# A change to a kernel

A Trainium2 kernel in raw Bass. Each change is traced through the code before it is run; then its result is given, and at the end why.

## The inputs

From the reference program:

~~~python
kernel_name = 'mk_vit_tower_postln_d4_tok_img1024_r4_c03c64'
~~~

The reference program's inputs, by name, type and shape:

~~~text
x: float32 [32, 3, 128, 128]
L0_tok_W: float32 [256, 768]
L0_tok_b: float32 [256]
L0_attn_qkv_w: float32 [768, 256]
L0_attn_q_norm_w: float32 [16]
L0_attn_q_norm_b: float32 [16]
L0_attn_k_norm_w: float32 [16]
L0_attn_k_norm_b: float32 [16]
L0_attn_proj_w: float32 [256, 256]
L0_attn_proj_b: float32 [256]
L0_ffn_norm_scale: float32 [256]
L0_ffn_w_router: float32 [8, 256]
L0_ffn_w_up: float32 [8, 1408, 256]
L0_ffn_w_down: float32 [8, 256, 704]
L1_attn_Wq: float32 [256, 256]
L1_attn_Wk: float32 [256, 256]
L1_attn_Wv: float32 [256, 256]
L1_attn_Wo: float32 [256, 256]
L1_attn_Wbet: float32 [256, 16]
L1_attn_Wf: float32 [256, 16]
L1_attn_norm_w: float32 [256]
L1_ffn_W_r: float32 [256, 256]
L1_ffn_W_k: float32 [256, 256]
L1_ffn_W_v: float32 [256, 256]
L1_ffn_mu_r: float32 [256]
L1_ffn_mu_k: float32 [256]
L2_attn_w_qkv: float32 [768, 256]
L2_attn_w_out: float32 [256, 256]
L2_ffn_controller: float32 [256, 16, 4]
L2_ffn_f1: float32 [256, 16, 4, 64]
L2_ffn_f2: float32 [16, 4, 64, 256]
L2_ffn_bias: float32 [16, 4, 64]
L3_attn_W: float32 [256, 256]
L3_attn_b: float32 [256]
L3_ffn_weight_int8: int8 [256, 256]
L3_ffn_weight_scale: float32 [256, 1]
L3_ffn_bias: float32 [256]
~~~

## The kernel

This version passes the check below. Parts that the changes do not touch are left out, as marked.

~~~python
from contextlib import ExitStack
import concourse.bass as bass
from concourse import mybir
ALU = mybir.AluOpType
ACT = mybir.ActivationFunctionType
AX = mybir.AxisListType
F32 = mybir.dt.float32
BF16 = mybir.dt.bfloat16
I32 = mybir.dt.int32
U32 = mybir.dt.uint32
I8 = mybir.dt.int8
P = 128
D = 256
DC = D // P
IMAGES = 32
TOK = 64
# ... lines 17 to 20 left out
HD = D // HEADS
# ... lines 22 to 34 left out
GROUP = 16
GPT = P // GROUP
CG = 4
MAGIC = 12582912.0
class Tally:
    def __init__(self, eng, sem, turn=0, per=0):
        self.eng, self.sem, self.base, self.n = eng, sem, turn * per, 0
    def mark(self, ins):
        ins.then_inc(self.sem, 1)
        self.n += 1
    def settle(self):
        self.eng.wait_ge(self.sem, self.base + self.n)
def starts_free(eng, sem, n):
    eng.sem_inc(sem, n)
def bcast(ap, axis, n):
    ap = ap.unsqueeze(axis)
    shape = [int(s) for s in ap.shape]
    shape[axis] = n
    return ap.to_broadcast(shape)
# ... lines 54 to 68 left out
        pe.matmul(out, ident, ident, start=True, stop=True, skip_group_check=True)
def transposes(pe, out, src, ident, chunks):
    for c in range(chunks):
        ins = pe.transpose(out[:, c, :], src[:, c * P:(c + 1) * P], ident)
    return ins
def attention_pe(pe, sem, turn, p, s, B, ident, ident_bf, mask, maskT, stage):
# ... lines 75 to 80 left out
    if stage in ("scores_a", "scores_b", "shifted_a", "shifted_b"):
        half = stage[-1] == "b"
# ... lines 83 to 119 left out
def attention_act(act, sem, turn, p, s, B, stage, scale):
# ... lines 121 to 129 left out
    if stage in ("exp_a", "exp_b"):
        half = stage == "exp_b"
# ... lines 132 to 140 left out
    if stage == "of":
        act.wait_ge(sem("of_made"), v)
        act.copy(s["of"].rearrange("p c n -> p (c n)"), B[2][:, 0:D]).then_inc(sem("of_copied"), 1)
def attention_dve(dve, sem, turn, p, s, B, tally, stage):
    v = turn * PAIR + p + 1
    if stage == "max":
        neg = heads(s["q_ext"])[:, :, HD].rearrange("p (c r) -> p r c", r=HR)
        for half in range(2):
            dve.wait_ge(sem("scores_made"), turn * 4 + 2 * half + p + 1)
# ... lines 150 to 154 left out
    if stage == "divide":
        dve.wait_ge(sem("o_made"), v)
# ... lines 157 to 164 left out
def score_matmuls(pe, S, QT, KT, masks=None):
# ... lines 166 to 168 left out
    for hf in range(DC):
        for r in range(HR):
            rows = slice(SLOT * r, SLOT * (r + 1))
            for i in range(2):
                at = slice(i * TOK, (i + 1) * TOK)
# ... lines 174 to 179 left out
        ins = pe.transpose(out[:, c * P:(c + 1) * P], probs[:, c * P:(c + 1) * P], ident)
    return ins
def weigh_values(pe, out, PT, VB):
    for c in range(CHUNKS):
        for i in range(2):
            at = slice(i * TOK, (i + 1) * TOK)
# ... lines 186 to 189 left out
def value_matmuls(pe, out, xT, w_v):
    for i in range(2):
        at = slice(i * TOK, (i + 1) * TOK)
# ... lines 193 to 210 left out
        banks = ctx.enter_context(nc.psum_tensor("banks", [P, 8, 512], F32))
        H = sb("H", [P, T, D])
        ident = sb("ident", [P, P])
# ... lines 214 to 235 left out
def rsqrt_pool(pool, sem_in, value, ap, half, sem_out):
    pool.wait_ge(sem_in, value)
    pool.tensor_tensor(ap, ap, half, ALU.pow).then_inc(sem_out, 1)
def embed_and_first_attention(nc, io, banks, H, ident, minus_half, loaded, scores_all, top, which, xn_rows, fetch_constants, first_constants):
    with ExitStack() as ctx:
        def sb(name, shape, dt=F32):
            return ctx.enter_context(nc.sbuf_tensor(name, shape, dt))
        sem = Sems(nc, ctx, "a")
# ... lines 244 to 282 left out
        S = banks[:, 0:4, :]
# ... lines 284 to 287 left out
        X = banks[:, 4, 0:D]
# ... lines 289 to 294 left out
        def halves(ap):
# ... lines 296 to 307 left out
        with nc.Block() as block:
# ... lines 309 to 353 left out
            def _(pe):
# ... lines 355 to 369 left out
                def turn_out(t):
                    pe.wait_ge(sem("o_divided"), t + 1)
                    transposes(pe, halves(OT), o[:, :], ident[:, :], DC).then_inc(sem("oT_made"), 1)
                def turn_h(t):
                    pe.wait_ge(sem("h_made"), t + 1)
                    transposes(pe, halves(HTB), H[:, t, :], ident[:, :], DC).then_inc(sem("hT_made"), 1)
# ... lines 376 to 380 left out
                def scores(t):
                    pe.wait_ge(sem("qT_copied"), t + 1)
                    pe.wait_ge(sem("kT_copied"), t + 1)
                    score_matmuls(pe, S, QT, KT).then_inc(sem("scored"), 1)
# ... lines 385 to 399 left out
                def turn_xn(t):
                    pe.wait_ge(sem("xn_made"), t + 1)
                    pe.wait_ge(sem("hT_copied"), min(t + 4, T))
                    transposes(pe, halves(XNT), xn_all[:, t, :], ident[:, :], DC).then_inc(sem("xnT_made"), 1)
# ... lines 404 to 431 left out
                def attend(t):
# ... lines 433 to 435 left out
                    weigh_values(pe, O, PT, VB[t % 2]).then_inc(sem("o_made"), 1)
# ... lines 437 to 456 left out
            def _(act):
                def copy_oT(t):
                    act.wait_ge(sem("oT_made"), t + 1)
                    act.copy(oT[:, :, :], halves(OT)).then_inc(sem("oT_copied"), 1)
                def copy_hT(t):
# ... lines 462 to 464 left out
                    act.copy(hT[:, :, :], halves(HTB)).then_inc(sem("hT_copied"), 1)
# ... lines 466 to 470 left out
                def exponent(t):
                    act.wait_ge(sem("shifted"), t + 1)
                    act.activation(probs[:, :], probs[:, :], ACT.Exp, scale=HD ** -0.5).then_inc(sem("probs"), 1)
                def head_guess(t):
# ... lines 475 to 480 left out
                    act.activation(guess[:, :], log_var[:, :], ACT.Exp, scale=-0.5).then_inc(sem("head_guess"), 1)
                def copy_v(t):
# ... lines 483 to 485 left out
                    else:
                        act.wait_ge(sem("o_made"), t - 1)
                    for e in range(2):
                        at = slice(e * TOK, (e + 1) * TOK)
# ... lines 490 to 492 left out
                def copy_xnT(t):
                    act.wait_ge(sem("xnT_made"), t + 1)
                    act.copy(xnT[:, :, :], halves(XNT)).then_inc(sem("xnT_copied"), 1)
                def copy_PT(t):
                    act.wait_ge(sem("PT_made"), t + 1)
                    act.copy(PT[:, 0:4, :].rearrange("p c n -> p (c n)"), PTB[:, 0:4 * P]).then_inc(sem("PT_low"), 1)
                def copy_qk(t):
                    act.wait_ge(sem("qkT_made"), t + 1)
                    act.activation(QT[:, :, :], halves(QKT[:, 0:D]), ACT.Identity, bias=head_w[:, 1:2],
                                   scale=head_w[:, 0:1]).then_inc(sem("qT_copied"), 1)
# ... lines 503 to 518 left out
            def _(dve):
                def embedded(t):
                    dve.wait_ge(sem("embedded"), t + 1)
                    dve.tensor_tensor(H[:, t, :], X, b_tok[:, :], ALU.add).then_inc(sem("h_made"), 1)
# ... lines 523 to 541 left out
                def head_sums(t):
# ... lines 543 to 545 left out
                    dve.tensor_reduce(hs[:, :], per_head(sq[:, :]), AX.X, ALU.add).then_inc(sem("head_sum"), 1)
# ... lines 547 to 577 left out
                def divide(t):
                    dve.wait_ge(sem("o_made"), t + 1)
# ... lines 580 to 615 left out
                dve.tensor_reduce(w_mean[:, :, :], heads, AX.X, ALU.add).then_inc(sem("w_sums"), 1)
# ... lines 617 to 635 left out
LOT = PAIRS // 4
# ... lines 637 to 646 left out
def expert_layer(nc, ctx, sem, io, banks, ident, const, const_in, scores_all, top, which, gate, xn_rows, token_rows,
# ... lines 648 to 659 left out
    both = sb("both", [P, T, E], BF16)
# ... lines 661 to 796 left out
    def scalar(act):
        def copy_rows(j):
# ... lines 799 to 801 left out
            act.copy(rowsT[j % 2][:, :, :].rearrange("p c n -> p (c n)"), XT).then_inc(sem("rowsT_copied"), 1)
# ... lines 803 to 874 left out
    def name_rows(dve, tally):
        tally.mark(dve.tensor_scalar(slot_at[:, :], slot[:, :], WHOLE, WHOLE, ALU.add, ALU.subtract))
        tally.settle()
        tally.mark(dve.scalar_tensor_tensor(out=row[:, :], in0=slot[:, :], scalar=MIDDLE, in1=slot_at[:, :], op0=ALU.add,
                                            op1=ALU.subtract))
# ... lines 880 to 885 left out
        for i in range(4):
            at = slice(i * LOT, (i + 1) * LOT)
# ... lines 888 to 937 left out
def vit_rest(nc, io, banks, H, ident, ident_bf, minus_half, const, const_in, scores_all, top, which, gate, xn_rows,
# ... lines 939 to 942 left out
    with ExitStack() as ctx:
        def sb(name, shape, dt=F32):
            return ctx.enter_context(nc.sbuf_tensor(name, shape, dt))
        sem = Sems(nc, ctx, "f")
# ... lines 947 to 980 left out
        with ExitStack() as work:
            work_sem = Sems(nc, work, "m")
            front = delta_front_buffers(nc, work)
# ... lines 984 to 987 left out
            delta = delta_layer(nc, work_sem, io, banks, H, ident, minus_half, token_rows, gate, chains, rates, front,
                                delta_chain_buffers(nc, work), experts["all_sent"],
                                [sem(f"stored_o{g}") for g in range(CG)], first_load(0), first_load(1),
# ... lines 991 to 1023 left out
                sp.dma_start(f1[g][:, :, :, :], io["f1"][g]).then_inc(f_in[g], 16)
                sp.dma_start(f2[g][:, :, :], io["f2"][g]).then_inc(f_in[g], 16)
        def next_o(sp, t):
            sp.wait_ge(sem(f"stored_o{2 * t // (IMAGES // CG)}"), 16)
            load_o(sp, t)
        middle_layers(nc, io, banks, H, ident, ident_bf, minus_half, keep, perm_t, sel, weights, next_o,
# ... lines 1030 to 1040 stand in the diff
        return ctx.enter_context(nc.sbuf_tensor(name, shape, dt))
    ng = IMAGES // CG * TOK
    return {"w": sb("w_delta", [P, DC, 3 * D]), "w_rate": sb("w_rate", [P, DC, 2 * HEADS]), "ys": sb("ys", [P, YS, 2, D]),
            "stats": [sb(f"stats_d{p}", [P, 6]) for p in range(2)], "agg": sb("agg_d", [P, T, 2]),
            "shift": sb("shift_d", [P, T]),
            "xT": [sb(f"xT_d{p}", [P, DC, ng]) for p in range(2)], "made": sb("made", [P, 6, ng]),
            "rate_made": sb("rate_made", [P, P])}
def delta_chain_buffers(nc, ctx):
    def sb(name, shape, dt=F32):
        return ctx.enter_context(nc.sbuf_tensor(name, shape, dt))
    b = {n: sb(f"chain_{n}", [P, CG, HD, TOK]) for n in "qkvo"}
    b.update({n: sb(n, [P, TOK, CG, HD]) for n in ("ka", "kb", "q_by_time")})
    b["rate"] = sb("rate", [P, CG, 2, TOK])
    b.update({n: sb(n, [P, CG, TOK]) for n in ("n2", "rn", "rn_tmp")})
# ... lines 1055 to 1057 left out
def delta_layer(nc, sem, io, banks, H, ident, minus_half, token_rows, gate, chains, rates, front, chain, all_sent,
                stored_o, first_loads, next_loads, prepare):
    IG = IMAGES // CG
    NT = IG * TOK // P
    w, w_rate, rate_made = (front[n] for n in ("w", "w_rate", "rate_made"))
    zeros = front["ys"][:, 0, :, :].rearrange("p k d -> p (k d)")
    stats, agg, shift, xT = (front[n] for n in ("stats", "agg", "shift", "xT"))
    ys = [front["ys"][:, p, :, :] for p in range(YS)]
    made_all = front["made"]
    made = [made_all[:, m, :] for m in range(6)]
    q, k, v, o = (chain[n] for n in "qkvo")
    ka, kb, qt = (chain[n] for n in ("ka", "kb", "q_by_time"))
    rate, n2, rn, tmp, f, small = (chain[n] for n in ("rate", "n2", "rn", "rn_tmp", "f", "small"))
# ... lines 1071 to 1091 stand in the diff
    def o_n2(n):
        return banks[:, 6, CG * CUTS[n]:CG * CUTS[n + 1]].rearrange("p (g t) -> p g t", g=CG)
    def chunk_squares(n):
        return squares[:, :, 0:CG * (CUTS[n + 1] - CUTS[n])]
    def turned_bank(t):
        return banks[:, t % 2, 0:D].rearrange("p (c n) -> p c n", c=DC)
    def rate_bank():
        return banks[:, 1, 0:P]
    def store_made(queue, g, m):
        queue.wait_ge(sem(f"made{m}"), g + 1)
        half = m % 2
        queue.dma_start(outs[m // 2][g, half * 8:half * 8 + 8, :, :, :].rearrange("h d b t -> (h d) b t"),
# ... lines 1104 to 1112 left out
    def sync(sp):
        def load_rows(t):
            sp.dma_start(ys[t % YS][:, :, :], token_rows[0:2 * T * P, :]
                         .rearrange("(k t p) d -> t p k d", k=2, p=P)[t]).then_inc(sem(f"ys{t % YS}"), 16)
# ... lines 1117 to 1119 left out
        def store_pair(first, g):
            store_made(sp, g, first)
            store_made(sp, g, first + 1)
# ... lines 1123 to 1165 left out
    def tensor(pe):
# ... lines 1167 to 1182 left out
        def project_tile(t):
            at = slice(t * P, (t + 1) * P)
            pe.wait_ge(sem("xT_copied"), t + 1)
            for m in (2, 3, 4, 5, 0, 1):
                for c in range(DC):
                    ins = pe.matmul(banks[:, 2 + m, at], w[:, c, m * P:(m + 1) * P], xT[0][:, c, at],
# ... lines 1189 to 1191 left out
        def rate_sums(g, copied):
# ... lines 1193 to 1195 left out
            for c in range(DC):
                images = xT[g % 2][:, c, :].rearrange("p (b j t) -> p j b t", b=2, j=NT)
                for j in range(NT):
                    rows = slice(2 * HEADS * j, 2 * HEADS * (j + 1))
                    ins = pe.matmul(rate_bank()[rows, :].rearrange("p (b t) -> p b t", b=2), w_rate[:, c, :],
# ... lines 1201 to 1220 stand in the diff
            for d in range(*SUM_PARTS[part]):
                ins = pe.matmul(o_n2(n), ident[:, :], chunk_squares(n)[:, d, :]
                                .rearrange("p (g t) -> p g t", g=CG), start=(d == 0), stop=(d == HD - 1))
            if part == len(SUM_PARTS) - 1:
                ins.then_inc(sem("o_summed"), 1)
# ... lines 1226 to 1270 left out
        pe.wait_ge(sem("rate_made"), CG)
        pe.wait_ge(sem("made0"), CG)
        pe.wait_ge(sem("made1"), CG)
        for b in (1, 0):
            for h in range(2):
                ins = pe.matmul(banks[:, 2 * b + h, :], ident[:, :], zeros, start=True, stop=True)
                if b == 0:
                    ins.then_inc(sem(f"state{h}"), 1)
# ... lines 1279 to 1289 stand in the diff
            act.activation(H[:, t, :], H[:, t, :], ACT.Identity, bias=shift[:, t:t + 1],
                           scale=agg[:, t, 1:2]).then_inc(sem("ln_done"), 1)
        def copy_xT(t):
            act.wait_ge(sem("xT_made"), t + 1)
            g, i = t // NT, t % NT
# ... lines 1295 to 1299 left out
            act.copy(xT[g % 2][:, :, i * P:(i + 1) * P], turned_bank(t)).then_inc(sem("xT_copied"), 1)
# ... lines 1301 to 1310 left out
        def values(g):
            evict(4, g, ACT.Copy)
            store_made(act, g, 4)
            store_made(act, g, 5)
        def rates_of(g):
            act.wait_ge(sem("rate_sums"), g + 1)
            if g:
                act.wait_ge(sem("rate_stored"), 16 * g)
            act.activation(rate_made[:, :], rate_bank(), ACT.Tanh, scale=0.5).then_inc(sem("rate_made"), 1)
        def square_keys(g):
            act.wait_ge(sem(f"chain_k{g}"), 16)
            act.square(o[:, g, :, :], k[:, g, :, :]).then_inc(sem("k_squared"), 1)
# ... lines 1323 to 1337 stand in the diff
                           ).then_inc(sem("on_mean"), 1)
        def guess(at, n):
            act.activation(rn[:, :, at], n2[:, :, at], ACT.Ln).then_inc(sem("on_log"), 1)
# ... lines 1341 to 1347 stand in the diff
                       o[:, :, :, CUTS[n]:CUTS[n + 1]]).then_inc(sem("o_squared"), 1)
        def square_last(n):
            a, b = LASTS[n]
            act.square(last_squares[n], o[:, :, :, a:b]).then_inc(sem("last_squared"), 1)
        norm(0)
# ... lines 1353 to 1396 left out
        turn_queries(0)
# ... lines 1398 to 1402 left out
        turn_queries(1)
        queries(3)
        square_keys(3)
        turn_queries(2)
        act.preload_act_table_set("natural_log_exp_and_others")
        act.wait_ge(sem("small_set"), 1)
        for g in range(CG):
# ... lines 1410 to 1443 stand in the diff
        act.wait_ge(sem("on_x"), 1)
        guess(summed_late, 2)
        first_loads(act)
    def vector(dve):
        once = Tally(dve, sem("dve_once"))
        def collect(t):
            p, x = t % 2, H[:, t, :]
            dve.wait_ge(sem(f"ys{t % YS}"), 16 * (t // YS) + 16)
            dve.scalar_tensor_tensor(out=x, in0=ys[t % YS][:, 0, :], scalar=gate[:, 0, t:t + 1],
                                     in1=x, op0=ALU.mult, op1=ALU.add).then_inc(sem("half_added"), 1)
            dve.wait_ge(sem("half_added"), t + 1)
            dve.scalar_tensor_tensor(out=x, in0=ys[t % YS][:, 1, :], scalar=gate[:, 1, t:t + 1],
# ... lines 1456 to 1462 left out
        def newton(x, y, z):
            once.mark(dve.tensor_tensor(z, y, y, ALU.mult))
            once.settle()
            once.mark(dve.scalar_tensor_tensor(out=z, in0=z, scalar=-0.5, in1=x, op0=ALU.mult, op1=ALU.mult))
            once.settle()
            once.mark(dve.scalar_tensor_tensor(out=y, in0=z, scalar=1.5, in1=y, op0=ALU.add, op1=ALU.mult))
            once.settle()
        def sum_keys(g):
            dve.wait_ge(sem("k_squared"), g + 1)
            once.mark(dve.tensor_reduce(n2[:, g, :], o[:, g, :, :].rearrange("p d t -> p t d"), AX.X, ALU.add))
            once.settle()
            once.mark(dve.tensor_scalar(n2[:, g, :], n2[:, g, :], 1e-12, None, ALU.add))
            once.settle()
            x, y = n2[:, g, :].bitcast(I32), rn[:, g, :].bitcast(I32)
            once.mark(dve.tensor_scalar(y, x, 1, None, ALU.logical_shift_right))
            once.settle()
            once.mark(dve.tensor_scalar(y, y, -1.0, float(0x5F3759DF), ALU.mult, ALU.add))
            once.settle()
            for _ in range(3):
# ... lines 1482 to 1531 stand in the diff
        once.settle()
        ends = n2[:, :, summed_late]
        dve.tensor_scalar(ends, ends, 1.0 / HD, 1e-6, ALU.mult, ALU.add).then_inc(sem("on_x"), 1)
        dve.wait_ge(sem("on_guess"), 2)
        newton(n2[:, :, summed_late], rn[:, :, summed_late], tmp[:, :, summed_late])
        dve.wait_ge(sem("rn_early"), 1)
        for g in range(CG):
            dve.tensor_tensor(o[:, g, :, :], o[:, g, :, :], bcast(rn[:, g, :], 1, HD), ALU.mult
                              ).then_inc(sem(f"normed_o{g}"), 1)
    def gpsimd(pool):
        def rstd(t):
            pool.wait_ge(sem("ln_var"), t + 1)
            pool.tensor_tensor(agg[:, t, 1:2], agg[:, t, 1:2], minus_half[:, 0:1], ALU.pow
                               ).then_inc(sem("ln_rstd"), 1)
            pool.wait_ge(sem("ln_rstd"), t + 1)
            pool.tensor_scalar(shift[:, t:t + 1], agg[:, t, 0:1], agg[:, t, 1:2], -1.0, ALU.mult, ALU.mult
                               ).then_inc(sem("ln_shift"), 1)
        def scale_keys(g):
# ... lines 1550 to 1555 stand in the diff
        pool.memset(small[:, :], 1e-6).then_inc(sem("small_set"), 1)
        prepare(pool)
# ... lines 1558 to 1586 stand in the diff
        pool.wait_ge(sem("rn_parts"), 1)
        pool.tensor_tensor(z, z, x, ALU.mult).then_inc(sem("rn_parts"), 1)
        pool.wait_ge(sem("rn_parts"), 2)
        pool.tensor_scalar(z, z, -0.5, 1.5, ALU.mult, ALU.add).then_inc(sem("rn_parts"), 1)
        pool.wait_ge(sem("rn_parts"), 3)
# ... lines 1592 to 1595 left out
def middle_weights(arena):
# ... lines 1597 to 1599 left out
    views, at = {}, 0
    for name, n in sizes:
        views[name] = arena[:, at:at + n]
        at += n
# ... lines 1604 to 1609 left out
def middle_buffers(later_res):
    flat = [r[:, :, :].rearrange("p n d -> p (n d)") for r in later_res]
# ... lines 1612 to 1624 left out
def middle_layers(nc, io, banks, H, ident, ident_bf, minus_half, keep, perm_t, sel, weights, next_o, o_in, fetch_more):
    with ExitStack() as ctx:
        def sb(name, shape, dt=F32):
            return ctx.enter_context(nc.sbuf_tensor(name, shape, dt))
        sem = Sems(nc, ctx, "b")
# ... lines 1630 to 1657 left out
        S = banks[:, 0:4, :]
# ... lines 1659 to 1672 left out
        def halves(ap):
# ... lines 1674 to 1681 left out
        with nc.Block() as block:
# ... lines 1683 to 1712 left out
            def _(pe):
                def turn_x1(t):
                    pe.wait_ge(sem("ln0_done"), t + 1)
                    transposes(pe, halves(X1T), x1[t % 2][:, :], ident[:, :], DC).then_inc(sem("x1T_made"), 1)
                def scores(t):
                    pe.wait_ge(sem("qkT_copied"), t + 1)
                    score_matmuls(pe, S, QT, KT, (ident_bf[:, :], mask[:, :])).then_inc(sem("scored"), 1)
# ... lines 1720 to 1726 left out
                def turn_x2(t):
# ... lines 1728 to 1730 left out
                    transposes(pe, halves(X2T), x2[t % 3][:, :], ident[:, :], DC).then_inc(sem("x2T_made"), 1)
# ... lines 1732 to 1742 left out
                def turn_x3(t):
# ... lines 1744 to 1748 left out
                    transposes(pe, halves(X3T), H[:, t, :], ident[:, :], DC).then_inc(sem("x3T_made"), 1)
# ... lines 1750 to 1782 left out
                def attend(t):
# ... lines 1784 to 1788 left out
                    weigh_values(pe, O, PT, VB[t % 2]).then_inc(sem("o_made"), 1)
# ... lines 1790 to 1801 left out
                def turn_out(t):
                    pe.wait_ge(sem("o_divided"), t + 1)
                    transposes(pe, halves(OT), o[:, :], ident[:, :], DC).then_inc(sem("oT_made"), 1)
# ... lines 1805 to 1826 left out
            def _(act):
# ... lines 1828 to 1833 left out
                def copy_x2T(t):
# ... lines 1835 to 1837 left out
                    act.copy(x2T[:, :, :], halves(X2T)).then_inc(sem("x2T_copied"), 1)
                def gates(t):
# ... lines 1840 to 1843 left out
                    act.activation(kr[:, :, :], halves(K), ACT.Relu).then_inc(sem("k_relu"), 1)
                    act.activation(gate[:, :], R, ACT.Tanh, scale=0.5).then_inc(sem("r_gate"), 1)
                def copy_x3T(t):
# ... lines 1847 to 1849 left out
                    act.copy(x3T[:, :, :], halves(X3T)).then_inc(sem("x3T_copied"), 1)
                def exponent(t):
                    act.wait_ge(sem("shifted"), t + 1)
                    act.activation(probs[:, :], probs[:, :], ACT.Exp, scale=HD ** -0.5).then_inc(sem("probs"), 1)
                def store_selected(t):
                    act.wait_ge(sem("selected"), t + 1)
                    for k in range(2):
                        at = t * GPT + 4 * k
# ... lines 1858 to 1860 left out
                def copy_PT(t):
                    act.wait_ge(sem("PT_made"), t + 1)
                    if t:
                        act.wait_ge(sem("o_made"), t)
                    act.copy(PT[:, 0:4, :].rearrange("p c n -> p (c n)"), PTB[:, 0:4 * P]).then_inc(sem("PT_low"), 1)
                def copy_qk(t):
# ... lines 1867 to 1870 left out
                    for e in range(2):
                        ins = act.activation(KT[:, :, :, e, :].rearrange("p c i k -> p (c i) k"),
                                             QKT[:, D:2 * D].rearrange("p (c k) -> p c k", k=TOK), ACT.Copy,
                                             scale=parity[:, e:e + 1])
                    ins.then_inc(sem("qkT_copied"), 1)
                def copy_oT(t):
# ... lines 1877 to 1879 left out
                    act.copy(oT[:, :, :], halves(OT)).then_inc(sem("oT_copied"), 1)
                def copy_v(t):
                    act.wait_ge(sem("v_made"), t + 1)
                    if t >= 2:
                        act.wait_ge(sem("o_made"), t - 1)
                    for e in range(2):
                        at = slice(e * TOK, (e + 1) * TOK)
# ... lines 1887 to 1893 left out
            def _(dve):
# ... lines 1895 to 1937 left out
                def permutation(t):
# ... lines 1939 to 1944 left out
                    dve.tensor_tensor(perm_t[:, t, :].rearrange("p (g t) -> p g t", t=GROUP),
                                      logits[:, :].rearrange("p (g t) -> p g t", t=GROUP),
                                      bcast(best[:, :], 2, GROUP), ALU.is_equal).then_inc(sem("perm"), 1)
                def copy_PT(t):
                    dve.wait_ge(sem("PT_made"), t + 1)
                    if t:
                        dve.wait_ge(sem("o_made"), t)
# ... lines 1952 to 1964 left out
                def divide(t):
                    dve.wait_ge(sem("o_made"), t + 1)
# ... lines 1967 to 1985 left out
def last_layers(nc, io, banks, H, ident, ident_bf, minus_half, sel, perm_t, f1, f2, f_in, inter, res, spare):
    with ExitStack() as ctx:
        def sb(name, shape, dt=F32):
            return ctx.enter_context(nc.sbuf_tensor(name, shape, dt))
        sem = Sems(nc, ctx, "z")
# ... lines 1991 to 1999 left out
        xT = [sb(f"xT_e{p}", [P, DC, 2, TOK + 1]) for p in range(2)]
# ... lines 2001 to 2007 left out
        scale = sb("scale_q", [P, 1])
# ... lines 2009 to 2023 left out
        def flat(ap):
# ... lines 2025 to 2039 left out
        def halves(ap):
# ... lines 2041 to 2046 left out
        with nc.Block() as block:
            @block.sync
            def _(sp):
# ... lines 2050 to 2056 left out
                def first_back(quads):
                    for p in range(3):
                        sp.wait_ge(sem(f"stored{p}"), 16 * len(range(p, quads.stop, 3)))
                    at = slice(4 * quads.start, 4 * quads.stop)
# ... lines 2061 to 2081 left out
            def _(pe):
# ... lines 2083 to 2107 left out
                def mix_back(t):
# ... lines 2109 to 2113 left out
                    for k in range(GPT // 2):
                        at = slice(k * 2 * GROUP, (k + 1) * 2 * GROUP)
# ... lines 2116 to 2118 left out
                def turn_x(t):
# ... lines 2120 to 2122 left out
                    transposes(pe, halves(turned_bank(t)), x[t % 4], ident[:, :], DC).then_inc(sem("xT_made"), 1)
# ... lines 2124 to 2178 left out
            def _(act):
# ... lines 2180 to 2194 left out
                def normed(n, dst, r, t):
                    act.wait_ge(sem(f"ln{n}_shift"), t + 1)
                    act.activation(dst, r, ACT.Identity, bias=shift[n][t % 2][:, :],
                                   scale=agg[n][t % 2][:, 1:2]).then_inc(sem(f"ln{n}_done"), 1)
# ... lines 2199 to 2202 left out
                def copy_xT(t):
# ... lines 2204 to 2207 left out
                    act.copy(segments(xT[t % 2])[:, :, 1:TOK + 1], spread(turned_bank(t))).then_inc(sem("xT_copied"), 1)
# ... lines 2209 to 2218 left out
                def copy_qT(t):
# ... lines 2220 to 2222 left out
                    act.copy(flat(qT[t % 2]), q_bank(t)).then_inc(sem("qT_copied"), 1)
# ... lines 2224 to 2231 left out
                def odd_third_norm(t):
                    if t % 2:
# ... lines 2234 to 2236 left out
                        act.activation(res_q[1], r3[1][:, :], ACT.Identity, bias=shift[3][1][:, :],
                                       scale=agg[3][1][:, 1:2]).then_inc(sem("third1"), 1)
# ... lines 2239 to 2246 left out
                act.copy(w[:, :, :], w8[:, :, :].bitcast(I8)).then_inc(sem("w_ready"), 1)
# ... lines 2248 to 2293 left out
            def _(dve):
# ... lines 2295 to 2350 left out
                dve.tensor_reduce(top[:, :], largest[:, :], AX.X, ALU.max).then_inc(sem("row_top"), 1)
                dve.wait_ge(sem("tops"), 1)
                dve.tensor_reduce(scale[:, :], banks[:, 2, 0:P], AX.X, ALU.max).then_inc(sem("largest_of_all"), 1)
                dve.wait_ge(sem("largest_of_all"), 1)
                dve.tensor_scalar(scale[:, :], scale[:, :], 1.0 / 127.0, 1e-5, ALU.mult, ALU.max
                                  ).then_inc(sem("scale"), 1)
                dve.wait_ge(sem("scale"), 1)
                dve.reciprocal(inv[:, :], scale[:, :]).then_inc(sem("inv"), 1)
# ... lines 2359 to 2485 left out
~~~

## The check

Each version is built for the chip and then run in the instruction-level simulator with its race detector on. The run must end, and the outputs must be finite and agree with the reference within bounds. A version can fail by a data race, a semaphore race, a deadlock, NaN or inf, wrong values, a read of memory that it has not written, or a refusal by the build. The simulator fills memory that was never written with NaN and refuses most reads of bytes that still belong to an earlier tile.

## Change 1, to the kernel above

~~~diff
--- before.py
+++ after.py
@@ -1030,11 +1030,13 @@
                       [sem(f"o_in{p}") for p in range(SLOTS_IN)], fetch_experts)
         last_layers(nc, io, banks, H, ident, ident_bf, minus_half, sel, perm_t, f1, f2, f_in, inter, res_x, spare)
 YS = 4
-CUTS = (0, 17, 34, 51)
+CUTS = (0, 18, 36, 52)
 IN_STEPS = len(CUTS) - 1
-LASTS = ((CUTS[-1], TOK - 2), (TOK - 2, TOK))
+TAIL = 2
+LASTS = ((CUTS[-1], TOK - TAIL), (TOK - TAIL, TOK))
 LAST = TOK - CUTS[-1]
-FOLDED = HD // 2
+ROW = HD + 2
+DIRECT = CG - 1
 SUM_PARTS = ((0, 3), (3, 6), (6, 9), (9, 12), (12, 14), (14, HD))
 def delta_front_buffers(nc, ctx):
     def sb(name, shape, dt=F32):
@@ -1071,21 +1073,28 @@
     states = "p n m -> p (n m)"
     def by_state(ap):
         return ap.rearrange("p (g v k) -> p g v k", g=CG, v=HD)
-    Sc = [by_state(xT[i][:, :, :].rearrange(states)) for i in range(2)]
+    outer = [by_state(xT[i][:, :, :].rearrange(states)) for i in range(2)]
     flat = made_all[:, :, :].rearrange(states)
-    n_prod, n_outer = CG * HD * (HD + 1), CG * HD * HD
-    prod = flat[:, 0:n_prod].rearrange("p (g v k) -> p g v k", g=CG, v=HD)
-    outer = by_state(flat[:, n_prod:n_prod + n_outer])
+    n_prod = 2 * CG * HD * ROW
+    prod_ring = flat[:, 0:n_prod].rearrange("p (r g v x) -> p r g v x", r=2, g=CG, v=HD)
+    prod = [prod_ring[:, i, :, :, :] for i in range(2)]
     squares = w[:, :, :].rearrange("p c n -> p (c n)")[:, 0:HD * CG * CUTS[1]].rearrange("p (d n) -> p d n", d=HD)
-    n_last = CG * HD * (TOK - 2 - CUTS[-1])
-    last_squares = [flat[:, n_prod + n_outer + a:n_prod + n_outer + b].rearrange("p (g d t) -> p g d t", g=CG, d=HD)
+    n_last = CG * HD * (TOK - TAIL - CUTS[-1])
+    last_squares = [flat[:, n_prod + a:n_prod + b].rearrange("p (g d t) -> p g d t", g=CG, d=HD)
                     for a, b in ((0, n_last), (n_last, CG * HD * LAST))]
-    products = [by_state(front["ys"][:, 2 * i:2 * i + 2, :, :].rearrange("p n k d -> p (n k d)")) for i in range(2)]
+    rows_flat = front["ys"][:, :, :, :].rearrange("p n k d -> p (n k d)")
+    n_zero, n_copy = 2 * D, 2 * HD * HD
+    dots = rows_flat[:, n_zero:n_zero + HD * (TOK - 1)].rearrange("p (d t) -> p d t", d=HD)
+    Sc_ring = rows_flat[:, n_zero:n_zero + n_copy].rearrange("p (r v k) -> p r v k", r=2, v=HD)
+    Sc = [Sc_ring[:, i, :, :] for i in range(2)]
+    u_ring = rows_flat[:, n_zero + n_copy:n_zero + n_copy + 2 * CG * HD].rearrange("p (r g v) -> p r g v", r=2, g=CG)
+    u = [u_ring[:, i, :, :] for i in range(2)]
+    products = q[:, :, :, :].rearrange("p g d t -> p (g d t)").rearrange("p (r s n k) -> p r s n k", r=2, s=2, k=HD)
+    link = rate[:, :, 0, :]
     def state(b):
         return banks[:, b:b + 2, :].rearrange("p b (g v k) -> p (b g) v k", v=HD, k=HD)
     S = [state(0), state(2)]
-    o_sum = [banks[:, b, 0:CG * HD].rearrange("p (g v) -> p g v", g=CG) for b in (5, 7)]
-    u = banks[:, 4, 0:CG * HD].rearrange("p (g v) -> p g v", g=CG)
+    o_sum = [banks[:, b, 0:2 * CG * HD] for b in (5, 7)]
     halves = [slice(2 * h, 2 * h + 2) for h in range(2)]
     summed_early, summed_late = slice(0, CUTS[-1]), slice(CUTS[-1], TOK)
     outs = [chains[n].rearrange("g (b h) (d t) -> g h d b t", h=HEADS, d=HD) for n in "qkv"]
@@ -1201,20 +1210,22 @@
                                     images[:, j, :, :], start=(c == 0), stop=(c == 1), skip_group_check=True)
             ins.then_inc(sem("rate_sums"), 1)
         def add_outer(t, h):
-            pe.wait_ge(sem(f"faded{h}"), t + 1)
-            pe.wait_ge(sem(f"outer_made{h}"), t + 1)
-            pe.matmul(S[(t + 1) % 2][:, halves[h], :, :], ident[:, :], outer[:, halves[h], :, :], start=False,
+            if t:
+                pe.wait_ge(sem(f"faded{h}"), t)
+            pe.wait_ge(sem("outer_made"), t + 1)
+            pe.matmul(S[t % 2][:, halves[h], :, :], ident[:, :], outer[t % 2][:, halves[h], :, :], start=False,
                       stop=True, skip_group_check=True).then_inc(sem(f"state{h}"), 1)
-        def sum_folded(t, h):
-            if h == 0:
-                pe.wait_ge(sem("qs_folded"), t + 1)
-                if t > 1:
-                    pe.wait_ge(sem("o_made"), t - 1)
-            for n in range(FOLDED // 2 * h, FOLDED // 2 * (h + 1)):
-                ins = pe.matmul(o_sum[t % 2], ident[:, :], products[t % 2][:, :, :, n], start=(n == 0),
-                                stop=(n == FOLDED - 1))
-            if h:
-                ins.then_inc(sem("o_folded"), 1)
+        def sum_pair(n, half):
+            if half == 0:
+                pe.wait_ge(sem("q_made"), 2 * n + 2)
+                pe.wait_ge(sem("q_copy_made"), 2 * n + 2)
+                if n > 1:
+                    pe.wait_ge(sem("o_made"), n - 1)
+            for k in range(HD // 2 * half, HD // 2 * (half + 1)):
+                ins = pe.matmul(o_sum[n % 2].rearrange("p (s n) -> p s n", s=2), ident[:, :],
+                                products[:, n % 2, :, :, k], start=(k == 0), stop=(k == HD - 1))
+            if half:
+                ins.then_inc(sem("o_summed_pair"), 1)
         def sum_squares(n, part):
             if part == 0:
                 pe.wait_ge(sem("o_squared"), n + 1)
@@ -1279,11 +1290,12 @@
         for t in range(TOK):
             for h in range(2):
                 add_outer(t, h)
-                if t >= 2:
-                    sum_folded(t - 2, h)
+            if t >= 3:
+                sum_pair((t - 3) // 2, (t - 3) % 2)
             for n in range(IN_STEPS):
-                if 0 <= t - CUTS[n + 1] - 6 < len(SUM_PARTS):
-                    sum_squares(n, t - CUTS[n + 1] - 6)
+                if 0 <= t - CUTS[n + 1] - 5 < len(SUM_PARTS):
+                    sum_squares(n, t - CUTS[n + 1] - 5)
+        sum_pair((TOK - TAIL) // 2 - 1, 1)
     def scalar(act):
         def norm(t):
             act.wait_ge(sem("ln_shift"), t + 1)
@@ -1323,15 +1335,27 @@
         def turn_queries(g):
             act.wait_ge(sem(f"chain_q{g}"), 16)
             act.copy(qt[:, :, g, :].rearrange("p t d -> p d t"), q[:, g, :, :]).then_inc(sem("q_turned"), 1)
-        def place_values(t, h):
-            return act.copy(prod[:, halves[h], :, HD], v[:, halves[h], :, t])
-        def copy_out(n, h):
-            if n > 2:
-                act.wait_ge(sem("qs_made"), n - 2)
-            act.copy(Sc[n % 2][:, halves[h], :, :], S[n % 2][:, halves[h], :, :]).then_inc(sem("state_copied"), 1)
-        def store_out(t):
-            act.wait_ge(sem("o_folded"), t + 1)
-            act.copy(o[:, :, :, t], o_sum[t % 2]).then_inc(sem("o_made"), 1)
+        def place_values(t):
+            act.copy(prod[t % 2][:, :, :, HD + 1], v[:, :, :, t]).then_inc(sem("values_placed"), 1)
+        def fade(t, h):
+            act.wait_ge(sem(f"state{h}"), t + 1)
+            act.wait_ge(sem("prod_made"), t + 1)
+            if t >= 2:
+                act.wait_ge(sem("q_made"), t - 1)
+            for g in (2 * h, 2 * h + 1):
+                ins = act.activation(S[t % 2][:, g, :, :].rearrange("p v k -> p (v k)"),
+                                     S[(t + 1) % 2][:, g, :, :].rearrange("p v k -> p (v k)"), ACT.Copy,
+                                     scale=rate[:, g, 1, t:t + 1])
+            ins.then_inc(sem(f"faded{h}"), 1)
+        def copy_last_group(j):
+            act.wait_ge(sem("state1"), j + 2)
+            if j >= 2:
+                act.wait_ge(sem("q_copy_made"), j - 1)
+            act.copy(Sc[j % 2], S[j % 2][:, DIRECT, :, :]).then_inc(sem("state_copied"), 1)
+        def store_pair(n):
+            act.wait_ge(sem("o_summed_pair"), n + 1)
+            act.copy(o[:, :, :, 2 * n:2 * n + 2], o_sum[n % 2].rearrange("p (s g d) -> p g d s", s=2, g=CG)
+                     ).then_inc(sem("o_made"), 1)
         def mean_out(n):
             act.wait_ge(sem("o_summed"), n + 1)
             act.activation(n2[:, :, CUTS[n]:CUTS[n + 1]], o_n2(n), ACT.Identity, scale=1.0 / HD, bias=small[:, 0:1]
@@ -1341,7 +1365,7 @@
             act.wait_ge(sem("on_log"), n)
             act.activation(rn[:, :, at], rn[:, :, at], ACT.Exp, scale=-0.5).then_inc(sem("on_guess"), 1)
         def square_out(n):
-            act.wait_ge(sem("o_made"), CUTS[n + 1])
+            act.wait_ge(sem("o_made"), CUTS[n + 1] // 2)
             if n:
                 act.wait_ge(sem("o_summed"), n)
             act.square(chunk_squares(n).rearrange("p d (g t) -> p g d t", g=CG),
@@ -1410,34 +1434,29 @@
             act.wait_ge(sem(f"chain_v{g}"), 16)
         for m in range(6):
             act.wait_ge(sem(f"stored{m}"), 16 * CG)
-        for h in range(2):
-            place_values(0, h).then_inc(sem("values_placed"), 1)
+        place_values(0)
+        place_values(1)
+        turn_queries(3)
         for t in range(TOK):
-            for h in range(2):
-                act.wait_ge(sem(f"prod_made{h}"), t + 1)
-                if t >= 2:
-                    act.wait_ge(sem("state_copied"), 2 * t - 3 + h)
-                for g in (2 * h, 2 * h + 1):
-                    ins = act.activation(S[(t + 1) % 2][:, g, :, :].rearrange("p v k -> p (v k)"),
-                                         S[t % 2][:, g, :, :].rearrange("p v k -> p (v k)"), ACT.Copy,
-                                         scale=rate[:, g, 1, t:t + 1])
-                if t + 1 < TOK:
-                    act.wait_ge(sem(f"u_made{h}"), t + 1)
-                    ins = place_values(t + 1, h)
-                ins.then_inc(sem(f"faded{h}"), 1)
-                if t:
-                    copy_out(t, h)
-            if t >= 3:
-                store_out(t - 3)
+            if t + 2 < TOK:
+                act.wait_ge(sem("u_made"), t + 1)
+                place_values(t + 2)
+            if t:
+                fade(t, 0)
+                fade(t, 1)
+            if 0 < t < TOK - 1:
+                copy_last_group(t - 1)
+            if t >= 5 and t % 2:
+                store_pair((t - 5) // 2)
             for n in range(IN_STEPS):
                 if t == CUTS[n + 1] + 4:
                     square_out(n)
-                if t == CUTS[n + 1] + 6 + len(SUM_PARTS):
+                if t == CUTS[n + 1] + 5 + len(SUM_PARTS):
                     mean_out(n)
-        store_out(TOK - 3)
+        store_pair((TOK - TAIL) // 2 - 1)
         act.wait_ge(sem("on_mean"), IN_STEPS)
         guess(summed_early, 1)
-        act.wait_ge(sem("o_made"), TOK - 2)
+        act.wait_ge(sem("o_made"), (TOK - TAIL) // 2)
         square_last(0)
         act.wait_ge(sem("last_o"), 2)
         square_last(1)
@@ -1482,50 +1501,77 @@
                 newton(n2[:, g, :], rn[:, g, :], tmp[:, g, :])
         def scale_keys(g):
             dve.wait_ge(sem(f"rates{g}"), 16)
+            if g >= 2:
+                dve.wait_ge(sem("kb_made"), g - 1)
+            by_rate, by_rn = f[:, 0, g % 2, :], f[:, 1, g % 2, :]
+            dve.scalar_tensor_tensor(out=by_rn, in0=rate[:, g, 0, :], scalar=1.0, in1=rn[:, g, :],
+                                     op0=ALU.add, op1=ALU.mult).then_inc(sem("kb_scale"), 1)
             once.mark(dve.tensor_scalar(rate[:, g, 1, :], rate[:, g, 1, :], 0.5, 0.5, ALU.mult, ALU.add))
             once.settle()
-            once.mark(dve.scalar_tensor_tensor(out=f[:, 0, g % 2, :], in0=rn[:, g, :], scalar=-1.0, in1=rate[:, g, 1, :],
+            once.mark(dve.scalar_tensor_tensor(out=by_rate, in0=rn[:, g, :], scalar=-1.0, in1=rate[:, g, 1, :],
                                                op0=ALU.mult, op1=ALU.mult))
+            dve.wait_ge(sem("kb_scale"), g + 1)
             once.settle()
-            if g >= 2:
-                dve.wait_ge(sem("kb_made"), g - 1)
-            dve.scalar_tensor_tensor(out=f[:, 1, g % 2, :], in0=rate[:, g, 0, :], scalar=1.0, in1=rn[:, g, :],
-                                     op0=ALU.add, op1=ALU.mult).then_inc(sem("kb_scale"), 1)
+            once.mark(dve.tensor_tensor(link[:, g, 1:], by_rate[:, 1:], by_rn[:, 0:TOK - 1], ALU.mult))
+            once.settle()
+            once.mark(dve.tensor_tensor(by_rate[:, 1:], by_rate[:, 1:], rate[:, g, 1, 0:TOK - 1], ALU.mult))
+            once.settle()
             once.mark(dve.tensor_tensor(ka[:, :, g, :].rearrange("p t d -> p d t"), k[:, g, :, :],
-                                        bcast(f[:, 0, g % 2, :], 1, HD), ALU.mult))
+                                        bcast(by_rate, 1, HD), ALU.mult))
+        def link_keys(g):
+            dve.wait_ge(sem("neighbours"), g + 1)
+            dve.tensor_reduce(n2[:, g, 1:], dots.rearrange("p d t -> p t d"), AX.X, ALU.add
+                              ).then_inc(sem("dots_summed"), 1)
+            dve.wait_ge(sem("dots_summed"), g + 1)
+            once.mark(dve.tensor_tensor(link[:, g, 1:], link[:, g, 1:], n2[:, g, 1:], ALU.mult))
         for t in range(T):
             collect(t)
         for g in range(CG):
             sum_keys(g)
             scale_keys(g)
+            link_keys(g)
         once.settle()
         for m in range(6):
             dve.wait_ge(sem(f"stored{m}"), 16 * CG)
-        dve.wait_ge(sem("kb_made"), CG)
-        dve.wait_ge(sem("values_placed"), 2)
+        once.mark(dve.memset(prod[0][:, :, :, HD], 0.0))
+        once.settle()
+        def read_keys(t):
+            for h in range(2):
+                dve.wait_ge(sem(f"state{h}"), max(t, 1))
+            if t >= 2:
+                dve.wait_ge(sem("u_made"), t - 1)
+            dve.tensor_tensor(prod[t % 2][:, :, :, 0:HD], S[t % 2], bcast(ka[:, t, :, :], 2, HD), ALU.mult
+                              ).then_inc(sem("prod_made"), 1)
+        def read_queries(j):
+            n = j // 2
+            if n >= 2:
+                dve.wait_ge(sem("o_summed_pair"), n - 1)
+            dve.tensor_tensor(products[:, n % 2, j % 2, 0:DIRECT * HD, :].rearrange("p (g v) k -> p g v k", g=DIRECT),
+                              S[j % 2][:, 0:DIRECT, :, :], bcast(qt[:, j, 0:DIRECT, :], 2, HD), ALU.mult
+                              ).then_inc(sem("q_made"), 1)
+        def read_last(j):
+            for h in range(2):
+                dve.wait_ge(sem(f"state{h}"), j + 2)
+            once.mark(dve.tensor_tensor(prod[j % 2][:, :, :, 0:HD], S[j % 2], bcast(qt[:, j, :, :], 2, HD), ALU.mult))
+            once.settle()
+            dve.tensor_reduce(o[:, :, :, j], prod[j % 2][:, :, :, 0:HD], AX.X, ALU.add).then_inc(sem("last_o"), 1)
         for t in range(TOK):
-            for h in range(2):
-                at = halves[h]
-                dve.wait_ge(sem(f"state{h}"), t + 1)
-                dve.tensor_tensor(prod[:, at, :, 0:HD], S[t % 2][:, at, :, :], bcast(ka[:, t, at, :], 2, HD),
-                                  ALU.mult).then_inc(sem(f"prod_made{h}"), 1)
-                dve.wait_ge(sem(f"prod_made{h}"), t + 1)
-                dve.tensor_reduce(u[:, at, :], prod[:, at, :, :], AX.X, ALU.add).then_inc(sem(f"u_made{h}"), 1)
-                dve.wait_ge(sem(f"u_made{h}"), t + 1)
-                dve.tensor_tensor(outer[:, at, :, :], bcast(kb[:, t, at, :], 2, HD), bcast(u[:, at, :], 3, HD),
-                                  ALU.mult).then_inc(sem(f"outer_made{h}"), 1)
-        last = TOK - 1
-        dve.wait_ge(sem("q_turned"), CG - 1)
-        dve.wait_ge(sem("last_turned"), 1)
-        for h in range(2):
-            dve.wait_ge(sem(f"state{h}"), TOK + 1)
-            once.mark(dve.tensor_tensor(prod[:, halves[h], :, 0:HD], S[TOK % 2][:, halves[h], :, :],
-                                        bcast(qt[:, last, halves[h], :], 2, HD), ALU.mult))
-            once.settle()
-            ins = dve.tensor_reduce(o[:, halves[h], :, last], prod[:, halves[h], :, 0:HD], AX.X, ALU.add)
-        ins.then_inc(sem("last_o"), 1)
-        dve.wait_ge(sem("qs_made"), TOK - 1)
-        dve.tensor_reduce(o[:, :, :, last - 1], products[(last - 1) % 2], AX.X, ALU.add).then_inc(sem("last_o"), 1)
+            if t == 3:
+                dve.wait_ge(sem("q_turned"), CG)
+            if t >= 3:
+                read_queries(t - 3)
+            read_keys(t)
+            dve.wait_ge(sem("prod_made"), t + 1)
+            dve.wait_ge(sem("values_placed"), t + 1)
+            if t:
+                dve.wait_ge(sem("corrected"), t)
+            if t >= 2:
+                dve.wait_ge(sem("outer_made"), t - 1)
+            dve.tensor_reduce(u[t % 2], prod[t % 2], AX.X, ALU.add).then_inc(sem("u_made"), 1)
+        read_queries(TOK - 3)
+        dve.wait_ge(sem("u_made"), TOK)
+        read_last(TOK - 2)
+        read_last(TOK - 1)
         for n, (a, b) in enumerate(LASTS):
             dve.wait_ge(sem("last_squared"), n + 1)
             once.mark(dve.tensor_reduce(n2[:, :, a:b], last_squares[n].rearrange("p g d t -> p g t d"), AX.X, ALU.add))
@@ -1550,6 +1596,18 @@
             pool.wait_ge(sem("kb_scale"), g + 1)
             pool.tensor_tensor(kb[:, :, g, :].rearrange("p t d -> p d t"), k[:, g, :, :],
                                bcast(f[:, 1, g % 2, :], 1, HD), ALU.mult).then_inc(sem("kb_made"), 1)
+        def multiply_neighbours(g):
+            pool.wait_ge(sem(f"chain_k{g}"), 16)
+            if g:
+                pool.wait_ge(sem("dots_summed"), g)
+            pool.tensor_tensor(dots, k[:, g, :, 1:], k[:, g, :, 0:TOK - 1], ALU.mult).then_inc(sem("neighbours"), 1)
+        def read_copy(j):
+            n = j // 2
+            pool.wait_ge(sem("state_copied"), j + 1)
+            if n >= 2:
+                pool.wait_ge(sem("o_summed_pair"), n - 1)
+            pool.tensor_tensor(products[:, n % 2, j % 2, DIRECT * HD:CG * HD, :], Sc[j % 2],
+                               bcast(qt[:, j, DIRECT, :], 1, HD), ALU.mult).then_inc(sem("q_copy_made"), 1)
         for t in range(T):
             rstd(t)
         pool.memset(zeros, 0.0).then_inc(sem("zeroed"), 1)
@@ -1558,29 +1616,32 @@
         load_chain(pool, 0, "v", v)
         load_chain(pool, 0, "q", q)
         load_chain(pool, 1, "v", v)
+        multiply_neighbours(0)
         scale_keys(0)
+        multiply_neighbours(1)
         load_chain(pool, 1, "q", q)
         scale_keys(1)
         load_chain(pool, 2, "v", v)
+        multiply_neighbours(2)
         scale_keys(2)
         load_chain(pool, 2, "q", q)
+        multiply_neighbours(3)
         scale_keys(3)
-        pool.wait_ge(sem(f"chain_q{CG - 1}"), 16)
-        pool.tensor_copy(qt[:, :, CG - 1, :].rearrange("p t d -> p d t"), q[:, CG - 1, :, :]
-                         ).then_inc(sem("last_turned"), 1)
-        pool.wait_ge(sem("last_turned"), 1)
-        pool.wait_ge(sem("q_turned"), CG - 1)
-        for t in range(TOK - 1):
-            pool.wait_ge(sem("state_copied"), 2 * t + 2)
-            if t > 1:
-                pool.wait_ge(sem("o_folded"), t - 1)
-            qs = products[t % 2]
-            pool.tensor_tensor(qs[:, :, :, :], Sc[(t + 1) % 2][:, :, :, :], bcast(qt[:, t, :, :], 2, HD),
-                               ALU.mult).then_inc(sem("qs_made"), 1)
-            if t < TOK - 2:
-                pool.wait_ge(sem("qs_made"), t + 1)
-                pool.tensor_tensor(qs[:, :, :, 0:FOLDED], qs[:, :, :, 0:FOLDED], qs[:, :, :, FOLDED:2 * FOLDED],
-                                   ALU.add).then_inc(sem("qs_folded"), 1)
+        pool.wait_ge(sem("kb_made"), CG)
+        for t in range(TOK):
+            pool.wait_ge(sem("u_made"), t + 1)
+            if t + 1 < TOK:
+                pool.tensor_tensor(prod[(t + 1) % 2][:, :, :, HD], u[t % 2], bcast(link[:, :, t + 1], 2, HD), ALU.mult
+                                   ).then_inc(sem("corrected"), 1)
+            if t >= 2:
+                for h in range(2):
+                    pool.wait_ge(sem(f"state{h}"), t)
+            pool.tensor_tensor(outer[t % 2], bcast(kb[:, t, :, :], 2, HD), bcast(u[t % 2], 3, HD), ALU.mult
+                               ).then_inc(sem("outer_made"), 1)
+            if t == 2:
+                pool.wait_ge(sem("q_turned"), CG)
+            if t >= 2:
+                read_copy(t - 2)
         x, y, z = (b[:, :, summed_early] for b in (n2, rn, tmp))
         pool.wait_ge(sem("on_guess"), 1)
         pool.tensor_tensor(z, y, y, ALU.mult).then_inc(sem("rn_parts"), 1)
~~~

### Trace

1. Hunks in order.
- Constants: `CUTS` becomes (0, 18, 36, 52), with `TAIL`, `ROW` = 18 and `DIRECT` = 3; `FOLDED` goes.
- Views: `outer` becomes a ring over `xT`. `prod` becomes a ring in `made`. `dots`, `Sc` and `u` sit in `ys`, `products` in `q`, `link` in `rate`. `o_sum` holds 128 columns in banks 5 and 7.
- PE: `add_outer` accumulates into `S[t % 2]`; `sum_pair` replaces `sum_folded`; the `sum_squares` timing shifts.
- ACT: `place_values`, `fade`, `copy_last_group`, `store_pair`, `turn_queries(3)`.
- DVE: `scale_keys`, `link_keys`, `read_keys`, `read_queries`, `read_last`.
- Pool: `multiply_neighbours`, `corrected`, `outer`, `read_copy`.

2. Sizes. The state view puts 2·HD·HD in 512 columns, so HD = 16. `made` has 6·512 = 3072 floats. `n_prod` = 2·4·16·18 = 2304, and the two `last_squares` together take 768, ending exactly at 3072. `squares` needs 16·4·18 = 1152 of 1536. `ys` has 2048 floats: zeros 0–511, `dots` 512–1519, `Sc` 512–1023, `u` 1024–1151. `products` is 2·2·64·16 = 4096, the size of `q`. All fit.

3. Do `dots` overwrite live `ys` rows? Chain k of group 0 depends only on early tiles. Pool first runs `rstd(t)` for all 16 tiles, and `ln_var` 16 follows every collect, so the rows are spent. `Sc` and `u` come later: DVE waits `dots_summed` before its first `u`, and ACT's first copy needs `state1` ≥ 2, downstream of `outer_made` and `u_made`.

4. Is the algebra right? With S_t the state before token t, u_t = v_t − a·rn·k_t·S_t and S_t = a_{t-1}S_{t-1} + kb_{t-1}u_{t-1}. `by_rate[:, 1:]` is multiplied by `rate[:, g, 1, 0:TOK - 1]`, giving the two-step factor. `link` = `by_rate[t]`·`by_rn[t-1]`·dot(k_t, k_{t-1}), taken before `by_rate` is rescaled. The settles separate those writes, and `kb_scale` covers `by_rn`. Column HD of `prod[0]` is zeroed for t=0. The correction is exact.

5. Key preparation, for deadlock. Pool runs neighbours(0), scale(0), neighbours(1), which waits `dots_summed` 1. DVE's link(0) needs only `neighbours` 1. DVE scale(2) needs `kb_made` 1 and scale(3) needs 2, both already reachable. The loads of k are in left-out lines, but sum_keys(g) already depended on them. No cycle shows.

6. State loop. Zero matmuls leave S[0] and S[1] zero with bits set and `state{h}` = 1. `add_outer(t)` brings it to t+2. read_keys(0) and read_keys(1) wait for 1 and read zeros; read_keys(30) waits for 30 (`add_outer(28)`) and reads S[0], the state before token 29, as step 4 requires. fade(30) reads S[1] after state 31 and writes S[0] after `prod_made` 31 and `q_made` 29, which is read_queries(28). PE then adds after `faded` 30. ACT writes leave the bits set, so PE accumulates as intended.

7. read_queries(j) has no state wait of its own. It runs at DVE t=j+3, after read_keys(j+2) waited for state j+2, which is `add_outer(j)`. For j=0 that is state 2 at t=2. At the end read_queries(61) follows read_keys(63), which waited for 63. Covered by those waits.

8. Rings. reduce(t) waits `values_placed` t+1, `corrected` t and `outer_made` t−1. place_values(t+2) waits `u_made` t+1, so the slot has been reduced. `corrected` writes slot (t+1)%2 after `u_made` t+1, which follows reduce(t−1). `outer[t%2]` is rewritten after state t, from `add_outer(t-2)`. First use of `outer` over `xT` follows the stored and rates waits. Each line closes its slot.

9. Queries. Four `q_turned` marks precede the DVE write at t=3 and the Pool write at t=2, so the overlay on `q` does not lose an unread group. sum_pair(0,0) at PE t=3 waits both counts at 2: DVE supplies read_queries(1) at t=4 after state 3, and Pool supplies read_copy(1) at t=3. Neither needs a PE step beyond t=3. For n=1 at t=5, DVE reaches read_queries(3) at t=6 with state 5 from `add_outer(3)`. Product slots are reused after `o_summed_pair` ≥ n−1, and PE banks 5/7 after `o_made` n−1.

10. Ends. copy_last_group covers j=0..61, making 62 marks. read_queries makes 61 in the loop and one after. PE t=63 waits for 62 of both, after `add_outer(63)`. fade(63) wants `q_made` 62, and DVE reaches it without fade(63). store_pair gives 30 in the loop and one after, 31 = (TOK−2)/2. read_last fills columns 62 and 63 and gives `last_o` 2, the count awaited. square_out at t=22, 40, 56 waits 9, 18, 26 pairs, all stored by t=21, 39, 55. Parts run at 57–62 for the last chunk, mean at 63.

11. Operands. Pool touches only SBUF now that `u`, `outer` and `Sc` are there, which fits the Trainium skill's page "PSUM — Partial Sum Buffer". Shapes: read_queries writes [P,3,16,16], read_copy [P,16,16], the sum [P,2,64], the store [P,4,16,2]. All agree.

12. Is the ACT write after the ACT read of group 3 ordered? copy_last_group(t−2) reads `S[t % 2][:, DIRECT]`; fade(t,1) writes it one iteration later with no wait on `state_copied`. The removed loop did wait for its own copy. No other engine carries that edge: `prod_made`, `q_made` and state t+1 do not depend on the last copy. What remains is ACT program order. The page "PSUM — Partial Sum Buffer" says the ScalarE queue is strict FIFO, and this is read-then-write with place_values and fade(t,0) between. The values should be right; whether the detector demands a semaphore here is open.

13. Bank conflicts. fade(t) reads S[(t−1)%2] after state t+1, and read_keys(t+1) reads those same banks after the same state. Nothing orders them, so ACT and DVE can read one bank together. The same skill page counts even such read-read pairs as a collision on silicon. No written bytes are involved, and the printed lines do not show whether the simulator reports read-read pairs. For pairs with a write, PE on S[t%2] follows both readers through `faded`, and the two halves use separate banks.

14. Weighing. Arithmetic, counts, sizes and the tail close. The remaining exposures are the unordered ACT/DVE read pair on a bank and the ACT self-ordered overwrite, both dependent on the detector's strictness. The riskiest new access with written data is fade's overwrite of S[t%2], closed against DVE's reads by `act.wait_ge(sem("q_made"), t - 1)` with `prod_made`. The forecast is a pass, with a data race as the alternative.

Verdict before the run: it passes the check (chance of passing: 66 in 100).

### Result

The version failed with a data race.

~~~text
PsumBankConflict: PSUM bank conflict (core 0): DVE READ(banks) and the earlier Activation READ(banks) both use PSUM bank 0, partitions 0-31, and nothing orders them: the earlier instruction is Activation instruction #465 and engine DVE is only synchronized with Activation instructions through #460.
Prior Instruction I-8653 : ACT Activation out=[dt.float32@banks_set+1280:[[4096, 128], [1, 256]]] in=[dt.float32@banks_set+256:[[4096, 128], [1, 256]], 0, dt.float32@rate_set+193:[[512, 128], [1, 1]], 0] func=ActivationFunctionType.Copy  update:S[m_faded0]++1
Current Instruction I-10441 : DVE TensorTensor wait:S[m_u_made]>=1 out=[dt.float32@made_set:[[3072, 128], [18, 64], [1, 16]]] in=[dt.float32@banks_set:[[4096, 128], [1, 1024]], dt.float32@ka_set+128:[[4096, 128], [16, 4], [0, 16], [1, 16]]] op=AluOpType.mult  update:S[m_prod_made]++1
~~~

## Trying a fix

Step 13 found it. `rate_set+193` is fade(1, 0), group 1 (128 + 64 + 1), reading `S[0]`; `ka_set+128` is read_keys(2), reading banks 0 and 1. DVE needs a wait behind that ACT read and the later group copy; read_last(62) likewise needs one behind fade(63).

~~~diff
--- before.py
+++ after.py
@@ -1540,4 +1540,5 @@
                 dve.wait_ge(sem(f"state{h}"), max(t, 1))
             if t >= 2:
+                dve.wait_ge(sem("state_copied"), t - 1)
                 dve.wait_ge(sem("u_made"), t - 1)
             dve.tensor_tensor(prod[t % 2][:, :, :, 0:HD], S[t % 2], bcast(ka[:, t, :, :], 2, HD), ALU.mult
@@ -1553,4 +1554,5 @@
             for h in range(2):
                 dve.wait_ge(sem(f"state{h}"), j + 2)
+                dve.wait_ge(sem(f"faded{h}"), TOK - 1)
             once.mark(dve.tensor_tensor(prod[j % 2][:, :, :, 0:HD], S[j % 2], bcast(qt[:, j, :, :], 2, HD), ALU.mult))
             once.settle()
~~~

Copy t-2 follows both halves of fade(t-1) on ACT, so its count orders both reads before read_keys(t) and read_queries(t-2). Through `prod_made` it also closes step 12's overwrite. Counts reach 62 copies and 63 fades. No cycle appears: fade(t-1) needs `q_made` t-2, from read_queries(t-3), issued before read_keys(t); its value placement needs only reduce(t-1). The remaining risk is another fault hidden behind the first, perhaps in the overlays, so a pass is likely but not certain. Chance of passing: 82 in 100.

The patched version passed the check.

The run confirms that the added waits cure the reported race and leave nothing the check reports; the patched version was not run on a chip. It gives up the overlap of `read_keys(t)` with `fade(t - 1, h)` and `copy_last_group(t - 2)`. No run tested the `read_last` wait alone. For j = TOK−1 it adds no order: `add_outer(63, h)`, behind state TOK+1, already waits for `faded{h}` 63.

## Why change 1 failed

The deciding rule, in the message and in the Trainium skill's "PSUM — Partial Sum Buffer": two engines must not use one bank and quadrant together, reads against reads included. On a chip an overlap raises `PSUM_COLLISION` and mostly corrupts the reads.

Before the change, the fade of a half waited for `prod_made{h}` t+1, DVE's read of that same state, and DVE's next read waited for the state that followed `faded{h}`.

The trace in hindsight. Step 13 found the exact pair: "Nothing orders them, so ACT and DVE can read one bank together." It then discounted it with "No written bytes are involved" and doubt about read-read reporting. Step 14 then called the pair dependent on the detector's strictness and forecast a pass, although the overlap is a fault on a chip whether or not a detector reports it. The skill page cited in that step counts read-read pairs as a hardware error with wrong data, so written bytes are not needed.

Step 13 also stopped at one pair. `copy_last_group(j)` reads the bank of group 3 that `read_keys(j + 2)` and `read_queries(j)` read too, and neither had a `state_copied` wait. `read_last(TOK - 2)` likewise shares `S[0]` with `fade(TOK - 1, h)`.

Step 12 left the ACT overwrite to queue order. In the patched version semaphores cover it too: `fade(t, 1)` waits `prod_made` t+1, whose `read_keys(t)` waits `state_copied` t−1. The message does not name that pair.

To carry over. When work on a PSUM state moves to another engine, pair every access to a bank and quadrant with every access by another engine to the same bank and quadrant, TensorE writes included, and require that semaphores order the two, directly or through other waits, even where both only read. Waiting on the same producer count does not order the two readers.
